# A change to a kernel

A Trainium2 kernel in raw Bass. Each change is traced through the code before it is run; then its result is given, and at the end why.

## The inputs

The reference program's inputs, by name, type and shape:

~~~text
x: float32 [2048, 512]
src: int32 [32768]
dst: int32 [32768]
edge_attr_16: float32 [32768, 16]
edge_attr_64: float32 [32768, 64]
L0_gnn_Wq: float32 [512, 512]
L0_gnn_bq: float32 [512]
L0_gnn_Wk: float32 [512, 512]
L0_gnn_bk: float32 [512]
L0_gnn_Wv: float32 [512, 512]
L0_gnn_bv: float32 [512]
L0_gnn_Wo: float32 [512, 512]
L0_gnn_bo: float32 [512]
L0_gnn_We: float32 [16, 8]
L0_gnn_be: float32 [8]
L0_mix_Wq: float32 [512, 512]
L0_mix_Wk: float32 [512, 512]
L0_mix_Wv: float32 [512, 512]
L0_mix_Wo: float32 [512, 512]
L0_mix_bo: float32 [512]
L0_mix_proj: float32 [266, 64]
L0_ffn_Wq: float32 [512, 512]
L0_ffn_Wgate: float32 [512, 4]
L0_ffn_Wk: float32 [512, 512]
L0_ffn_Wv: float32 [512, 512]
L0_ffn_Wb: float32 [512, 8]
L0_ffn_Wa: float32 [512, 8]
L0_ffn_A_log: float32 [8]
L0_ffn_dt_bias: float32 [8]
L0_ffn_Wg: float32 [512, 512]
L0_ffn_o_norm_weight: float32 [64]
L0_ffn_Wo: float32 [512, 512]
L1_gnn_W_e: float32 [64, 512]
L1_gnn_b_e: float32 [512]
L1_gnn_W1: float32 [512, 1024]
L1_gnn_b1: float32 [1024]
L1_gnn_g1: float32 [1024]
L1_gnn_beta1: float32 [1024]
L1_gnn_W2: float32 [1024, 512]
L1_gnn_b2: float32 [512]
L1_gnn_g2: float32 [512]
L1_gnn_beta2: float32 [512]
L1_gnn_eps: float32 []
L1_mix_W_qkv: float32 [1536, 512]
L1_mix_W_proj: float32 [512, 512]
L1_mix_b_proj: float32 [512]
L1_ffn_gate_weight: float32 [1, 512, 8]
L1_ffn_experts: float32 [8, 512, 512]
~~~

## The kernel

This version passes the check below. Parts that the changes do not touch are left out, as marked.

~~~python
import numpy as np
import concourse.bass as bass
from concourse import mybir
from contextlib import ExitStack
F32 = mybir.dt.float32
I32 = mybir.dt.int32
F32H = mybir.dt.float32r
BF16 = mybir.dt.bfloat16
ALU = mybir.AluOpType
AF = mybir.ActivationFunctionType
AX = mybir.AxisListType
P = 128
N, D = 2048, 512
NT = N // P
KC = D // P
H, HD = 8, 64
HV = HD + 2
G = 64
E = 32768
EC = E // P
NK = 16
HALVES = 2
GW = G // HALVES
TG = 2
EG = EC // TG + NT
# ... lines 26 to 66 left out
    at, n = {}, 0
    for name, a in parts.items():
        at[name] = (n, a.shape[1])
# ... lines 70 to 74 left out
    def up(self, by=1):
        self.total += by
        return self.sem, by
    def at(self, n):
        return self.sem, self.base + n
    def now(self):
        return self.sem, self.base + self.total
class Signals:
    def __init__(self, nc, ctx):
        self.nc, self.ctx, self.idle, self.n = nc, ctx, {"": [], "hw": [], "sw": []}, 0
    def take(self, kind=""):
        if not self.idle[kind]:
            self.n += 1
            self.idle[kind].append(Signal(self.ctx.enter_context(self.nc.semaphore(f"signal_{kind}{self.n}"))))
        return self.idle[kind].pop(0)
    def several(self, n, kind=""):
        return [self.take(kind) for _ in range(n)]
# ... lines 92 to 117 left out
def program(nc, I, const_at, out):
    PE, ACT, DVE, POOL, SP = nc.tensor, nc.scalar, nc.vector, nc.gpsimd, nc.sync
    everyone = (PE, ACT, DVE, POOL, SP)
    ctx = ExitStack()
    with ctx:
        sig = Signals(nc, ctx)
        pairs = [ctx.enter_context(nc.psum_tensor(f"bank{2 * i}", [P, 2, 512], F32)) for i in range(4)]
        bank = [pairs[i // 2][:, i % 2, :] for i in range(8)]
# ... lines 126 to 151 left out
        def tensors(s, stage):
            def sb(name, shape, dt=F32):
                return s.enter_context(nc.sbuf_tensor(f"{stage}_{name}", shape, dt))
# ... lines 155 to 160 left out
        def const(name):
            a, w = const_at[name]
            return C[:, a:a + w]
# ... lines 164 to 168 left out
        for i in range(4):
            SP.dma_start(X[:, 4 * i:4 * i + 4, :], x_tiles[:, 4 * i:4 * i + 4, :]).then_inc(*x_in[i].up(16))
            if i == 0:
                SP.dma_start(C[:, :], I["const"][:, 0:cw]).then_inc(*c_in.up(16))
# ... lines 173 to 183 left out
        sb = tensors(perf, "perf")
# ... lines 185 to 200 left out
        sb = tensors(early, "sort")
# ... lines 202 to 223 left out
        hot, run = (va2[:, i * NK * EC:(i + 1) * NK * EC].rearrange("p (b c) -> p b c", b=NK) for i in range(2))
# ... lines 225 to 253 left out
        def add_offset(first, last):
            part = rec0[:, first:last, 0:H]
            POOL.tensor_tensor(part, part, rep(be[:, :], last - first), ALU.add).then_inc(*offset.up())
# ... lines 257 to 259 left out
        def sync():
# ... lines 261 to 265 left out
            def attributes(i):
                SP.wait_ge(*turned.at(4 * (i - 1)))
# ... lines 268 to 293 left out
        def pool():
# ... lines 295 to 309 left out
            for c in range(FIRST_ROWS):
                if c % 8 == 0:
                    POOL.wait_ge(*added.at(c // 8 + 1))
# ... lines 313 to 316 left out
        def tensor():
            PE.wait_ge(*c_in.at(16))
            def edge_bias(j):
                if j == 0:
                    PE.wait_ge(*we_in.at(16 * 8))
                PE.wait_ge(*copied.at(j + 1))
                if j >= 2:
                    PE.wait_ge(*added.at(j - 1))
# ... lines 325 to 327 left out
            def squares(b):
# ... lines 329 to 333 left out
                a.then_inc(*summed.up())
# ... lines 335 to 350 left out
            for i in range(NF):
# ... lines 352 to 365 left out
                if i >= 1:
                    PE.wait_ge(*copied.at(i))
                PE.transpose(bank[2][:, 0:P], ea[:, i // 4 % 2, 8 * (i % 4):8 * (i % 4) + 8, :].rearrange("p a b -> p (a b)"),
                             ident).then_inc(*turned.up())
# ... lines 370 to 382 left out
        def scalar():
            def edge_bias(j):
                ACT.wait_ge(*biased.at(j + 1))
                ACT.activation(rec0[:, 8 * j:8 * j + 8, 0:H], bank[3 + j % 2][:, 0:64].rearrange("p (a b) -> p a b", b=H),
                               AF.Copy).then_inc(*added.up())
# ... lines 388 to 391 left out
            def gather_sums(b):
                ACT.wait_ge(*summed.at(b + 1))
                ACT.activation(sq[:, 4 * b % SQ, :], bank[5], AF.Copy).then_inc(*gathered.up())
            def set_diagonal(b):
                side, m = b // 4, b % 4
                ACT.wait_ge(*sums_turned.at(b + 1))
                ACT.activation(diag[:, side, :, 2 * m:2 * m + 2].rearrange("p (n k) i -> p n k i", n=4),
                               bank[6].rearrange("p (k n c) -> p n k c", k=4, n=4)[:, :, :, 0:2], AF.Copy,
                               scale=-0.5 * dn * dn).then_inc(*diagonal.up())
            for i in range(NF):
# ... lines 402 to 407 left out
                if i >= SQ:
                    ACT.wait_ge(*summed.at((i - SQ) // 4 + 1))
                    if (i - SQ) % 4 == 0:
                        ACT.wait_ge(*sums_turned.at((i - SQ) // 4 + 1))
                ACT.activation(sq[:, i % SQ, :], bank[i % 2], AF.Square).then_inc(*squared.up())
# ... lines 413 to 416 left out
                ACT.wait_ge(*turned.at(i + 1))
                if i >= 2:
                    ACT.wait_ge(*biased.at(i - 1))
                ACT.activation(eaT[:, i % 2, :], bank[2][:, 0:P], AF.Copy).then_inc(*copied.up())
# ... lines 421 to 525 left out
        sb = tensors(late, "mix")
# ... lines 527 to 564 left out
        def pool():
            POOL.wait_ge(*added.at(NF))
# ... lines 567 to 606 left out
        def tensor():
# ... lines 608 to 619 left out
            PE.wait_ge(*added.at(NF))
# ... lines 621 to 734 left out
        def scalar():
# ... lines 736 to 745 left out
            for n in range(NP):
# ... lines 747 to 750 left out
                for i in range(2):
                    ACT.activation(ex[:, n % 4, i, :], pairs[n % 2][:, i, 0:M], AF.Exp, bias=mk[:, t, 2 * p + i:2 * p + i + 1],
                                   scale=-1.0).then_inc(*exped.up())
            def query_exp(n):
# ... lines 755 to 760 left out
                for i in range(2):
                    ACT.activation(ex[:, n % 4, i, :], pairs[n % 2][:, i, 0:M], AF.Exp, bias=t1[:, n % 4, 1, i:i + 1],
                                   scale=-1.0).then_inc(*q_exped.up())
# ... lines 764 to 876 left out
        PER, SOME = 16, 4
# ... lines 878 to 882 left out
        bias = biased.enter_context(nc.sbuf_tensor("bias", [P, NT, HALVES, H, GW], F32))
# ... lines 884 to 887 left out
        with ExitStack() as s:
            sb = tensors(s, "bias")
            rec = sb("rec", [P, 3, PER, R0])
            hot = sb("hot", [P, 2, PER, P])
# ... lines 892 to 896 left out
            far = sb("far", [P, 2, SOME, P])
            cleared, rec1_set, apart, prepared, picked, by_pool, by_dve, summed, added = signals = sig.several(9)
            rec_in = sig.several(3, "hw")
# ... lines 900 to 902 left out
            def sync():
                for g in range(EB // PER):
                    if g >= 3:
                        SP.wait_ge(*summed.at((g - 2) * PER // TG))
                    SP.dma_start(rec[:, g % 3, :, :], table[:, g * PER:(g + 1) * PER, :]).then_inc(*rec_in[g % 3].up(16))
# ... lines 908 to 913 left out
            def scalar():
                def near(b):
                    g, ks = tiles_of(b)
                    ACT.wait_ge(*apart.at(b + 1))
                    if b * SOME >= 2 * PER:
                        ACT.wait_ge(*summed.at((b * SOME - 2 * PER + SOME) // TG))
                    ACT.activation(hot[:, g % 2, ks, :], far[:, b % 2, :, :], AF.Relu, bias=1.0, scale=-1.0
                                   ).then_inc(*prepared.up())
                for b in range(blocks):
                    g, ks = tiles_of(b)
                    ACT.wait_ge(*rec_in[g % 3].at(16 * (g // 3 + 1)))
                    if b >= 2:
                        ACT.wait_ge(*prepared.at(b - 1))
                    for k in range(SOME):
                        a = ACT.activation(far[:, b % 2, k, :], const("iota"), AF.Square,
                                           bias=rec[:, g % 3, ks.start + k, H:H + 1], scale=-1.0)
                    a.then_inc(*apart.up())
# ... lines 931 to 940 left out
            def multiply(engine, u, signal):
                i = TG * u
                g, k, q = i // PER, i % PER, i % 8
                engine.wait_ge(*picked.at(i // SOME + 1))
                if i >= 8:
                    engine.wait_ge(*summed.at((i - 8) // TG + 1))
# ... lines 947 to 950 left out
            def tensor():
                for u in range(groups):
                    i = TG * u
                    PE.wait_ge(*prepared.at(i // SOME + 1))
                    if by_vector(u):
                        PE.wait_ge(*by_dve.at(u // 5 + 1))
                    else:
                        PE.wait_ge(*by_pool.at(u - u // 5 + 1))
                    if u >= 8:
                        PE.wait_ge(*added.at(u - 7))
# ... lines 961 to 963 left out
                    a.then_inc(*summed.up())
            def vector():
                def pick(b):
                    g, ks = tiles_of(b)
                    DVE.wait_ge(*rec_in[g % 3].at(16 * (g // 3 + 1)))
                    if b * SOME >= 2 * PER:
                        DVE.wait_ge(*summed.at((b * SOME - 2 * PER + SOME) // TG))
                    DVE.tensor_tensor(col[:, g % 2, ks, :], rep(const("iota")[:, 0:GW], SOME), mid(rec[:, g % 3, ks, H + 1], GW),
                                      ALU.is_equal).then_inc(*picked.up())
# ... lines 973 to 976 left out
                for u in range(groups):
# ... lines 978 to 984 left out
                    DVE.wait_ge(*summed.at(u + 1))
                    if u >= 1:
                        DVE.wait_ge(*added.at(u))
                    DVE.tensor_tensor(flat[:, bass.ds(at, W)], flat[:, bass.ds(at, W)], bank[u % 8][:, 0:W],
                                      ALU.add).then_inc(*added.up())
# ... lines 990 to 997 left out
        with ExitStack() as s:
# ... lines 999 to 1048 left out
            def scalar():
# ... lines 1050 to 1058 left out
                def unit(u):
                    g, side, m = unit_of(u)
                    to, offset_, scale = ((qT, bq, HD ** -0.5), (kT, bk, 1.0))[side]
# ... lines 1062 to 1064 left out
                    ACT.activation(to[:, g % 2, m, :], bank[6 + u % 2][:, 0:2 * P], AF.Identity, bias=offset_[:, m:m + 1],
                                   scale=scale).then_inc(*unit_free.up())
                for u in range(8):
                    unit(u)
                for t in range(STEPS):
# ... lines 1070 to 1078 left out
                    if 1 <= t <= NT:
                        ACT.wait_ge(*turned.at(t))
# ... lines 1081 to 1098 left out
            def pool():
# ... lines 1100 to 1108 left out
                def ahead(n):
# ... lines 1110 to 1114 left out
                    if t >= 1 and n % ROWS in (2, 4, 6):
                        POOL.wait_ge(*{2: turned, 4: mixed, 6: projected}[n % ROWS].at(t))
# ... lines 1117 to 1119 left out
            def tensor():
# ... lines 1121 to 1142 left out
                for t in range(STEPS):
# ... lines 1144 to 1159 left out
                    if 1 <= t <= NT:
# ... lines 1161 to 1163 left out
                        a.then_inc(*turned.up())
# ... lines 1165 to 1167 left out
                    if 1 <= t <= NT:
                        PE.wait_ge(*pT_ready.at(t))
                        PE.wait_ge(*v_ready.at(t))
                        if t >= 3:
                            PE.wait_ge(*copied.at(t - 2))
# ... lines 1173 to 1196 left out
            def vector():
# ... lines 1198 to 1219 left out
                for t in range(STEPS):
# ... lines 1221 to 1225 left out
                    if t < NT:
# ... lines 1227 to 1233 left out
                        a.then_inc(*raw.up())
                        DVE.wait_ge(*raw.at(t + 1))
# ... lines 1236 to 1240 left out
                    if t < NT:
# ... lines 1242 to 1248 left out
                        if t >= 2:
                            DVE.wait_ge(*turned.at(t - 1))
# ... lines 1251 to 1257 left out
                    if 2 <= t < NT + 2:
                        u = t - 2
                        DVE.wait_ge(*multiplied.at(u + 1))
                        DVE.tensor_copy(sm[:, u, :], main_bank(u)[:, 0:20]).then_inc(*copied.up())
# ... lines 1262 to 1284 left out
        with ExitStack() as s:
# ... lines 1286 to 1306 left out
            product, active, squared, summed, variance, inverse, halved, scaled, placed = signals = sig.several(9)
            slots_out = sig.several(RING, "sw")
            slotg_out = sig.take("sw")
            def sync():
# ... lines 1311 to 1317 left out
                for t in range(EARLY_GATES):
                    SP.wait_ge(*active.at(3 * NT + t + 1))
                    SP.dma_start(gate_rows[t * P:(t + 1) * P, :], gates[:, t, :]).then_inc(*gates_out.up(16))
            def tensor():
                for n in range(3 * NT):
# ... lines 1323 to 1327 left out
                    if n >= BANKS:
                        PE.wait_ge(*active.at(n - BANKS + 1))
# ... lines 1330 to 1334 left out
                for t in range(EARLY_GATES):
                    n = 3 * NT + t
                    PE.wait_ge(*active.at(n - BANKS + 1))
# ... lines 1338 to 1341 left out
            def scalar():
# ... lines 1343 to 1346 left out
                ACT.activation(gt[:, 0, :, :], sm[:, :, 4:12], AF.Exp, scale=-1.0).then_inc(*beta_e.up())
                ACT.wait_ge(*size.at(1))
                ACT.activation(gt[:, 3, :, :], gt[:, 2, :, :], AF.Exp, scale=-1.0).then_inc(*soft_e.up())
# ... lines 1350 to 1353 left out
                for t in range(NT):
# ... lines 1355 to 1357 left out
                    for k in range(3):
                        n = 3 * t + k
                        ACT.wait_ge(*product.at(n + 1))
                        ACT.activation(rw[:, r, k * D:(k + 1) * D], bank[3 + n % BANKS], AF.Silu).then_inc(*active.up())
                    ACT.wait_ge(*active.at(3 * t + 2))
                    if t >= 2:
                        ACT.wait_ge(*summed.at(t - 1))
                    ACT.activation(sq[:, t % 2, :], rw[:, r, 0:2 * D], AF.Square).then_inc(*squared.up())
                for t in range(EARLY_GATES):
                    n = 3 * NT + t
                    ACT.wait_ge(*product.at(n + 1))
                    ACT.activation(gates[:, t, :], bank[3 + n % BANKS], AF.Silu).then_inc(*active.up())
            def pool():
                def put(t):
                    POOL.wait_ge(*active.at(3 * t + 3))
# ... lines 1373 to 1395 left out
            def sums(t):
                r = t % RING
                DVE.wait_ge(*squared.at(t + 1))
                DVE.tensor_reduce(ss[:, r, :], sq[:, t % 2, :].rearrange("p (h d) -> p h d", d=HD), AX.X,
                                  ALU.add).then_inc(*summed.up())
                DVE.wait_ge(*summed.at(t + 1))
                DVE.tensor_scalar(ss[:, r, :], ss[:, r, :], 1.0, 1e-6, ALU.mult, ALU.add).then_inc(*variance.up())
            def scale(t):
# ... lines 1404 to 1486 left out
        keep = layer.enter_context(nc.sbuf_tensor("keep", [P, 8 * D], F32))
        with ExitStack() as s:
# ... lines 1489 to 1532 left out
            masked, turned, kq_ready, decay_sum, decay_ready, weighed, gram, BA_ready, kd_ready, low_masked = ahead
# ... lines 1534 to 1571 left out
            for q in range(NBT):
# ... lines 1573 to 1575 left out
                for k in range(30, 0, -1):
                    at = 0.75 + (7.3 if q else 3.0) * (31 - k) / 31
                    part = at - int(at)
                    part = part + 0.5 if part < 0.18 else 0.76 + 0.66 * (part - 0.18)
# ... lines 1580 to 1602 left out
            def sync():
                for _, what, n in plan:
                    if what == "load qk":
                        if n >= 3:
                            SP.wait_ge(*turned.at(2 * (n - 3) + 2))
# ... lines 1608 to 1615 left out
                    if what == "B out":
                        SP.wait_ge(*BA_ready.at(2 * n + 2))
                        for b in range(4):
                            part = slice(32 * b, 32 * b + 32)
# ... lines 1620 to 1631 left out
                    if what == "UL in":
# ... lines 1633 to 1638 left out
                        for b in range(4):
                            part = slice(32 * b, 32 * b + 32)
                            SP.dma_start(U[part, at, :, part], block_rows(sol_u, q, tt, b)).then_inc(*ul_in[at].up(16))
# ... lines 1642 to 1650 left out
                    if what == "gate weights":
                        SP.wait_ge(*turned.at(NC))
# ... lines 1653 to 1668 left out
            def pool():
# ... lines 1670 to 1672 left out
                POOL.tensor_copy(after_half[:, :], const("after"))
                POOL.tensor_copy(mask_bits[:, 0, :], ident)
                POOL.tensor_copy(mask_bits[:, 1, :], const("outside")).then_inc(*tables.up())
# ... lines 1676 to 1702 left out
            def scalar():
# ... lines 1704 to 1706 left out
                for _, what, n in plan:
# ... lines 1708 to 1724 left out
                    if what == "kq":
                        ACT.wait_ge(*turned.at(n + 1))
# ... lines 1727 to 1757 left out
                    if what == "T copy":
                        ACT.wait_ge(*T_done.at(n + 1))
                        ACT.activation(U[0:64, t % 2, hs, 64:128], bank[3][0:64, 256:512].rearrange("p (h n) -> p h n", h=HG),
                                       AF.Copy, scale=-1.0).then_inc(*T_ready.up())
                    if what == "w":
# ... lines 1763 to 1765 left out
                        ACT.activation(flat4(w[:, :, :]), MA[:, 256:512], AF.Copy, scale=-1.0).then_inc(*w_ready.up())
            def tensor():
                PE.wait_ge(*rates_in.at(16))
                for i, c in enumerate(("upto", "ones", "after")):
                    PE.matmul(bank[i][:, 0:ST * H], const(c), gt[:, :, H:2 * H], start=True, stop=True).then_inc(*rates.up())
                PE.wait_ge(*factors.at(3))
                for _, what, n in plan:
# ... lines 1773 to 1785 left out
                    if what not in ("turn", "decay", "gram", "Z", "U", "Zb and T", "through", "solve", "sums"):
                        continue
                    if what == "Zb and T":
# ... lines 1789 to 1809 left out
                        continue
# ... lines 1811 to 1813 left out
                    ends = ((slice(0, 64), MA), (slice(64, 128), MB))
                    if what == "turn":
# ... lines 1816 to 1825 left out
                        a.then_inc(*turned.up())
# ... lines 1827 to 1839 left out
                    if what == "gram":
# ... lines 1841 to 1845 left out
                        for i in range(2):
                            for e, half in enumerate((slice(0, 64), slice(64, 128))):
# ... lines 1848 to 1908 left out
            def vector():
# ... lines 1910 to 1914 left out
                for _, what, n in plan:
# ... lines 1916 to 1936 left out
                    if what not in ("BA", "r", "state", "o"):
                        continue
# ... lines 1939 to 1997 left out
        with ExitStack() as s:
# ... lines 1999 to 2014 left out
            (first_part, mixed, squared, summed, variance, inverse, weighed, gated, ready, o_turned, oT_ready, projected,
             ended) = merged = sig.several(13)
            (stats, aggregated, variance2, inverse2, normed, shifted, begun, turned, moved, eps_set) = of_norm = sig.several(10)
            zeroed, k_done, v_done, k_ready, v_ready, kv_sum, kv_ready = of_sums = sig.several(7)
            plan = []
            for t in range(NT):
                for what, at in (("gather", -2.5), ("weigh", -0.9), ("mix", 0.0), ("square", 0.1), ("reduce", 0.22), ("pow", 0.3),
                                 ("scale", 0.45), ("turn", 0.7), ("oT", 0.8), ("project", 1.0), ("add", 1.32), ("stats", 1.34),
                                 ("pow 2", 1.4), ("norm", 1.6), ("shift", 1.7), ("store", 1.8), ("begin", 1.85), ("turn 2", 2.02),
                                 ("xnT", 2.1), ("K", 2.3), ("k", 2.55), ("V", 2.6), ("v", 2.9), ("kv", 3.3)):
                    plan.append((t + at, what, t))
# ... lines 2026 to 2028 left out
            def sync():
# ... lines 2030 to 2038 left out
                for _, what, t in plan:
# ... lines 2040 to 2042 left out
                    if what == "scale" and t == NT - 1:
# ... lines 2044 to 2048 left out
                    if what == "gather" and 4 <= t < NT - LATE_GATES:
# ... lines 2050 to 2054 left out
            def pool():
                for _, what, t in plan:
                    q = t % 4
                    if what == "gather":
# ... lines 2059 to 2091 left out
            def tensor():
# ... lines 2093 to 2097 left out
                for _, what, t in plan:
                    q = t % 4
                    if what == "turn":
# ... lines 2101 to 2116 left out
                    if what == "turn 2":
# ... lines 2118 to 2124 left out
                        a.then_inc(*turned.up())
# ... lines 2126 to 2145 left out
            def scalar():
# ... lines 2147 to 2153 left out
                for _, what, t in plan:
                    q = t % 4
                    if what == "square":
                        ACT.wait_ge(*mixed.at(t + 1))
                        ACT.activation(ab[:, q, 1, :], ab[:, q, 0, :], AF.Square).then_inc(*squared.up())
# ... lines 2159 to 2165 left out
                    if what == "begin":
# ... lines 2167 to 2169 left out
                        ACT.activation(acc[:, t, :], xn[:, t % 2, :], AF.Copy, scale=epsr[:, 0:1]).then_inc(*begun.up())
                    if what == "xnT":
                        ACT.wait_ge(*turned.at(t + 1))
# ... lines 2173 to 2182 left out
            def vector():
                DVE.wait_ge(*eps_in.at(16))
                DVE.tensor_scalar(epsr[:, :], epsr[:, :], 1.0, None, ALU.add).then_inc(*eps_set.up())
                for _, what, t in plan:
# ... lines 2187 to 2194 left out
                    if what == "reduce":
                        DVE.wait_ge(*squared.at(t + 1))
                        DVE.tensor_reduce(ss[:, q, :], ab[:, q, 1, :].rearrange("p (h d) -> p h d", d=HD), AX.X,
                                          ALU.add).then_inc(*summed.up())
                        DVE.wait_ge(*summed.at(t + 1))
# ... lines 2200 to 2202 left out
                    if what == "scale":
# ... lines 2204 to 2218 left out
                    if what == "norm":
                        DVE.wait_ge(*inverse2.at(t + 1))
                        if t >= 2:
                            DVE.wait_ge(*turned.at(t - 1))
# ... lines 2223 to 2233 left out
                for p_ in range(KC):
                    for j in range(2):
                        half, at = slice(j * HD, (j + 1) * HD), (p_ % 2 * 2 + j) * HV
# ... lines 2237 to 2244 left out
        rec = keep[:, 0:3 * PER * R1].rearrange("p (a k w) -> p a k w", a=3, k=PER)
        table = sorted_edge.rearrange("(p n) w -> p n w", p=P)
        rec_in = sig.several(3, "hw")
        with ExitStack() as s:
# ... lines 2249 to 2253 left out
            rec2 = sb("rec", [P, RB, R1])
            sc_edge, attr_in = sig.several(CB, "sw"), sig.several(CB, "hw")
            extra_in, blanked = of_edges = sig.several(2)
            (offset, q_done, q_ready, product, plus, inverse, normed, o_turned, oT_ready, projected,
             ended) = signals = sig.several(11)
            plan = []
            for i in range(NT):
                plan.append((i - 8 if i < 4 else i - 3.75, "Q", i))
                plan.append((i - 7.5 if i < 4 else i - 3.4, "q", i))
            for t in range(NT):
                for what, at in (("product", 0.0), ("o", 0.25), ("turn", 1.1), ("oT", 1.2), ("project", 1.5), ("add", 1.95)):
                    plan.append((t + at, what, t))
            plan.sort(key=lambda x: x[0])
            def sync():
# ... lines 2268 to 2277 left out
                for g in range(3):
                    SP.dma_start(rec[:, g, :, :], table[:, g * PER:(g + 1) * PER, :]).then_inc(*rec_in[g].up(16))
# ... lines 2280 to 2292 left out
            def tensor():
                PE.wait_ge(*late_in.at(32))
                for _, what, t in plan:
# ... lines 2296 to 2312 left out
                    if what == "turn":
# ... lines 2314 to 2348 left out
                        DVE.wait_ge(*inverse.at(t + 1))
                        if t >= 2:
                            DVE.wait_ge(*o_turned.at(t - 1))
                        DVE.tensor_tensor(o[:, t % 2, :].rearrange("p (a h d) -> p a h d", a=2, h=4), sums[:, :, :, 0:HD],
                                          r3.unsqueeze(3).broadcast_to([P, 2, 4, HD]), ALU.mult).then_inc(*normed.up())
                    if what == "add":
                        DVE.wait_ge(*projected.at(t + 1))
                        DVE.wait_ge(*offset.at(t + 1))
                        DVE.tensor_tensor(X[:, t, :], X[:, t, :], bank[7], ALU.add).then_inc(*ended.up())
            sync()
            pool()
            tensor()
            scalar()
            vector()
            meet(everyone, ("", signals + of_edges), ("hw", [late_in, bo_in] + attr_in), ("sw", sc_edge))
        layer.close()
        w1 = conv_layer.enter_context(nc.sbuf_tensor("mlp_w1", [P, KC, 2 * D], F32))
        w2 = keep[:, :].rearrange("p (c n) -> p c n", c=2 * KC)
        vec = conv_layer.enter_context(nc.sbuf_tensor("mlp_vec", [P, 6, 2 * KC], F32))
        wg = conv_layer.enter_context(nc.sbuf_tensor("wg3", [P, KC, FE], F32))
        w1_in, w2_in, vec_in, wg_in = sig.several(4, "hw")
        with ExitStack() as s:
            sb = tensors(s, "conv")
            we = sb("we", [P, D])
            HALF = PER // 2
            hot = sb("hot", [P, 2, PER, P], F32H)
            src = sb("src", [P, 4, 2, D])
# ... lines 2376 to 2397 stand in the diff
            def sync():
                for j in range(2):
                    SP.dma_start(we[64 * j:64 * j + 64, :], I["L1_gnn_W_e"]).then_inc(*we_in.up(16))
# ... lines 2401 to 2407 stand in the diff
                    if g == 4:
                        SP.dma_start(w1[:, :, :], rows(I["L1_gnn_W1"])).then_inc(*w1_in.up(16))
                        with nc.allow_non_contiguous_dma(reason="small columns"):
                            for i, (n, w) in enumerate((("b1", 8), ("g1", 8), ("beta1", 8), ("b2", 4), ("g2", 4), ("beta2", 4))):
                                SP.dma_start(vec[:, i, 0:w], I["L1_gnn_" + n].rearrange("(c p) -> p c", p=P)).then_inc(*vec_in.up(16))
                        SP.dma_start(wg[:, :, :], rows(I["L1_ffn_gate_weight"][0])).then_inc(*wg_in.up(16))
            def pool():
                for _, what, n in plan:
                    if what == "gather":
                        g, k = n // HALF, 2 * (n % HALF)
                        POOL.wait_ge(*rec_in[g % 3].at(16 * (g // 3 + 1)))
                        if n >= 4:
                            POOL.wait_ge(*raw.at(n - 3))
                        for j in range(2):
                            POOL.indirect_dma_start(
                                out=src[:, n % 4, j, :], out_offset=None, in_=xn_rows,
                                in_offset=bass.IndirectOffsetOnAxis(ap=rec[:, g % 3, k + j, 65:66].bitcast(I32), axis=0)
                            ).then_inc(*src_in[n % 4].up(16))
# ... lines 2426 to 2432 stand in the diff
                        PE.wait_ge(*packed.at(g + 1))
                        if n >= 3:
                            PE.wait_ge(*raw.at(n - 2))
                        PE.transpose(bank[2 + 2 * q][:, 0:P], att[:, g % 2, k // 2, :], ident).then_inc(*turned.up())
                    if what == "edge":
                        PE.wait_ge(*copied.at(n + 1))
                        for j in range(2):
                            half = slice(64 * j, 64 * j + 64)
                            a = PE.matmul(bank[2 + 2 * q + j][:, :], eT[half, q, :], we[half, :], start=True, stop=True)
# ... lines 2442 to 2448 stand in the diff
                            for j in range(2):
                                a = PE.matmul(bank[n % 2][:, :], hot[:, g % 2, k + j, :].bitcast(F32), msg[:, q, j, :],
                                              start=j == 0, stop=j == 1)
# ... lines 2452 to 2465 stand in the diff
                        if n >= 2:
                            ACT.wait_ge(*turned.at((n - 1) * HALF))
                        ACT.activation(att[:, n % 2, :, :].rearrange("p h (j w) -> p (h j) w", j=2), rec[:, n % 3, :, 0:64],
                                       AF.Copy).then_inc(*packed.up())
                    if what == "eT":
                        ACT.wait_ge(*turned.at(n + 1))
                        if n >= 3:
                            ACT.wait_ge(*edge_part.at(n - 2))
                        ACT.activation(eT[:, q, :], bank[2 + 2 * q][:, 0:P], AF.Copy).then_inc(*copied.up())
                    if what == "relu":
                        ACT.wait_ge(*raw.at(n + 1))
# ... lines 2477 to 2487 stand in the diff
                        g, ks = i // PER, slice(i % PER, i % PER + SOME)
                        DVE.wait_ge(*rec_in[g % 3].at(16 * (g // 3 + 1)))
# ... lines 2490 to 2496 stand in the diff
                        if n >= 3:
                            DVE.wait_ge(*summed.at(n - 2))
# ... lines 2499 to 2507 stand in the diff
                            _, starts = nc.values_load_multi_w_load_instructions(
                                bucket[0:1, 1, n:n + 4], engines=(mybir.EngineType.DVE,), min_val=0, max_val=(NT - 1) * D,
                                skip_runtime_bounds_check_because="the sort has bounded them")
                        at = starts[n % 4]
                        DVE.wait_ge(*summed.at(n + 1))
                        if n >= 1:
                            DVE.wait_ge(*added.at(n))
                        DVE.tensor_tensor(flat[:, bass.ds(at, D)], flat[:, bass.ds(at, D)], bank[n % 2][:, :],
                                          ALU.add).then_inc(*added.up())
            sync()
            pool()
            tensor()
            scalar()
            vector()
            meet(everyone, ("", signals), ("hw", [we_in] + rec_in), ("sw", src_in))
        layer = conv_layer
        NB = N // 512
        mlp = ExitStack()
        sb = tensors(mlp, "mlp")
        hT = sb("hT", [P, KC, N])
        h1 = sb("h1", [P, 2 * KC, N])
        outs = (2 * KC, KC)
        st = [sb(f"st{i}", [P, outs[i], NB, 6]) for i in range(2)]
        mv = [sb(f"mv{i}", [P, outs[i], 2]) for i in range(2)]
        turned, by_act, by_dve, back, ended = moves = sig.several(5)
        product, biased, stats, aggregated, variance, inverse, own, factors, activated = layers = [sig.several(2) for _ in range(9)]
# ... lines 2534 to 2547 left out
        def weights(x):
            if x < 4:
                for sign in (by_act, by_dve):
# ... lines 2551 to 2572 left out
        def columns(nb):
            return slice(nb * 512, (nb + 1) * 512)
        def moved(t):
            return (by_act, by_dve)[t % 2].at(t // 2 + 1)
        def tensor():
            def turn(nb):
                for t in range(4 * nb, 4 * nb + 4):
# ... lines 2580 to 2583 left out
                    a.then_inc(*turned.up())
            turn(0)
            turn(1)
            PE.wait_ge(*w1_in.at(16))
            for i in range(2 * KC * NB):
# ... lines 2589 to 2598 left out
                if i + 2 < NB:
                    turn(i + 2)
# ... lines 2601 to 2664 left out
        def scalar():
            for t in range(0, NT, 2):
                ACT.wait_ge(*turned.at(t + 1))
                ACT.activation(hT[:, :, t * P:(t + 1) * P], bank[4 + t % 4].rearrange("p (c n) -> p c n", c=KC),
                               AF.Copy).then_inc(*by_act.up())
            ACT.wait_ge(*vec_in.at(96))
            for i in range(2):
                def activate(m, part=slice(0, N)):
                    ACT.wait_ge(*factors[i].at(m + 1))
                    ACT.activation(dst[i][:, m, part], dst[i][:, m, part], AF.Silu, bias=mv[i][:, m, 0:1],
                                   scale=mv[i][:, m, 1:2]).then_inc(*activated[i].up())
                for n in range(outs[i] * NB):
                    m, nb = n // NB, n % NB
                    ACT.wait_ge(*product[i].at(n + 1))
                    ACT.activation(dst[i][:, m, columns(nb)], bank[4 * i + n % 4], AF.Identity,
                                   bias=vec[:, 3 * i, m:m + 1]).then_inc(*biased[i].up())
# ... lines 2681 to 2696 left out
        def vector():
            for t in range(1, NT, 2):
                DVE.wait_ge(*turned.at(t + 1))
                DVE.tensor_copy(hT[:, :, t * P:(t + 1) * P], bank[4 + t % 4].rearrange("p (c n) -> p c n", c=KC)
                                ).then_inc(*by_dve.up())
# ... lines 2702 to 2706 left out
            for i in range(2):
                v = 3 * i
                for n in range(outs[i] * NB):
# ... lines 2710 to 2715 left out
                    if nb < NB - 1:
                        continue
# ... lines 2718 to 2762 left out
        with ExitStack() as s:
# ... lines 2764 to 2777 left out
            (own, by_partition, over_all, equals, counted_equals, chosen, counted, marked, weighed, told, numbered,
             cleared) = signals = sig.several(12)
# ... lines 2780 to 2782 left out
            turned, xT_ready, product, ye_ready = of_experts = sig.several(4)
            def pool():
# ... lines 2785 to 2790 left out
                def bring(t):
                    if t >= 4:
                        POOL.wait_ge(*turned.at(t - 3))
# ... lines 2794 to 2808 left out
            def tensor():
# ... lines 2810 to 2825 left out
                def turn(t):
# ... lines 2827 to 2831 left out
                    a.then_inc(*turned.up())
                turn(0)
                turn(1)
                for t in range(NT):
# ... lines 2836 to 2844 left out
                    if t + 2 < NT:
                        turn(t + 2)
            def scalar():
                ACT.wait_ge(*xn_kept.now())
                for t in range(NT):
                    ACT.wait_ge(*turned.at(t + 1))
# ... lines 2851 to 2859 left out
            def vector():
# ... lines 2861 to 2869 left out
                for i in range(ROUNDS):
                    now, after = held[:, i % 2, :, :], held[:, (i + 1) % 2, 0, :]
                    k = ROUNDS - 1 - i
                    digits = const("digits")[:, 3 * k:3 * k + 3].unsqueeze(2).broadcast_to([P, 3, FE])
# ... lines 2874 to 2886 left out
                DVE.tensor_tensor(V["win"], V["g"], mid(least, NT), ALU.is_equal).then_inc(*equals.up())
# ... lines 2888 to 2912 left out
                step(DVE.tensor_tensor(hot_hi[:, :, :], rep(const("iota")[:, 0:NT], NT), mid(hi_f[:, :], NT), ALU.is_equal))
                DVE.tensor_tensor(found[:, :, 0, :], hot_hi[:, :, :], mid(const("number"), NT), ALU.mult)
                DVE.tensor_tensor(found[:, :, 1, :], hot_hi[:, :, :], mid(w_of[:, :], NT), ALU.mult).then_inc(*weighed.up())
                for i in range(4):
                    DVE.tensor_tensor(hot_lo[:, 4 * i:4 * i + 4, :], rep(const("iota"), 4), mid(lo_f[:, 4 * i:4 * i + 4], P),
                                      ALU.is_equal).then_inc(*marked.up())
# ... lines 2919 to 2934 left out
            meet(everyone, ("", signals + of_experts), ("hw", ew_in + [x_kept, x_out, xn_kept]), ("sw", xe_in + ye_out))
        mlp.close()
        layer.close()
def kernel(**inputs):
# ... lines 2939 to 2943 left out
    for name, a in list(inputs.items()) + [("const", table), ("L0_mix_projT", np.asarray(inputs["L0_mix_proj"]).T),
# ... lines 2945 to 2956 left out
~~~

## The check

Each version is built for the chip and then run in the instruction-level simulator with its race detector on. The run must end, and the outputs must be finite and agree with the reference within bounds. A version can fail by a data race, a semaphore race, a deadlock, NaN or inf, wrong values, a read of memory that it has not written, or a refusal by the build. The simulator fills memory that was never written with NaN and refuses most reads of bytes that still belong to an earlier tile.

## Change 1, to the kernel above

~~~diff
--- before.py
+++ after.py
@@ -2376,22 +2376,36 @@
             msg = sb("msg", [P, 3, 2, D])
             high, low = (sb(n, [P, 2, 2, D], F32H) for n in ("high", "low"))
             eT = sb("eT", [P, 3, P])
+            far = sb("far", [P, 2, SOME, P])
             att = sb("att", [P, 2, HALF, P])
             flat = acc[:, :, :].rearrange("p t d -> p (t d)")
             we_in = sig.take("hw")
             src_in = sig.several(4, "sw")
-            packed, prepared, turned, copied, edge_part, raw, active, lowered, summed, added = signals = sig.several(10)
+            (packed, by_act, by_dve, apart, turned, copied, edge_part, raw, active, lowered, summed,
+             added) = signals = sig.several(12)
+            USED = (E - 1 + NT * (TG * P - 1)) // (TG * P)
+            EVERY = 3
             def in_halves(n):
-                return n % 4 == 1
+                return n % EVERY == 1
+            def on_scalar(b):
+                return b % 2 == 0
+            def scalars(b):
+                return sum(on_scalar(x) for x in range(b))
+            def hot_ready(b):
+                return by_act.at(scalars(b) + 1) if on_scalar(b) else by_dve.at(b - scalars(b) + 1)
             plan = []
-            for n in range(EG):
-                for what, at in (("gather", -3.9), ("turn", -3.05), ("eT", -2.9), ("edge", -2.15), ("raw", -1.8), ("relu", -1.25),
+            for n in range(USED):
+                for what, at in (("gather", -3.9), ("turn", -3.5), ("eT", -3.4), ("edge", -2.15), ("raw", -1.8), ("relu", -1.25),
                                  ("sum", 0.0), ("add", 0.6)):
                     plan.append((n + at, what, n))
                 if in_halves(n):
                     plan.append((n - 0.7, "low", n))
-                if n % 2 == 0:
+                if n % 2 == 0 and not on_scalar(n // 2):
                     plan.append((n - 2.2, "hot", n // 2))
+                if n % 2 == 0 and on_scalar(n // 2):
+                    plan.append((n - 3.9, "far", (n // 2, 0)))
+                    plan.append((n - 2.9, "far", (n // 2, 1)))
+                    plan.append((n - 2.1, "near", n // 2))
                 if n % HALF == 0:
                     plan.append((n - 3.0, "pack", n // HALF))
             plan.sort(key=lambda x: x[0])
@@ -2401,7 +2415,9 @@
                 for g in range(3, EG // HALF):
                     n = (g - 2) * HALF
                     SP.wait_ge(*packed.at(g - 2))
-                    SP.wait_ge(*prepared.at(2 * n // SOME))
+                    b = 2 * n // SOME
+                    SP.wait_ge(*by_act.at(scalars(b)))
+                    SP.wait_ge(*by_dve.at(b - scalars(b)))
                     for q in range(4):
                         SP.wait_ge(*src_in[q].at(32 * len(range(q, n, 4))))
                     SP.dma_start(rec[:, g % 3, :, :], table[:, g * PER:(g + 1) * PER, :]).then_inc(*rec_in[g % 3].up(16))
@@ -2426,7 +2442,7 @@
             def tensor():
                 PE.wait_ge(*we_in.at(32))
                 for _, what, n in plan:
-                    if what in ("hot", "pack"):
+                    if what in ("hot", "far", "near", "pack"):
                         continue
                     g, k, q = n // HALF, 2 * (n % HALF), n % 3
                     if what == "turn":
@@ -2442,7 +2458,7 @@
                         a.then_inc(*edge_part.up())
                     if what == "sum":
                         PE.wait_ge(*active.at(n + 1))
-                        PE.wait_ge(*prepared.at(2 * n // SOME + 1))
+                        PE.wait_ge(*hot_ready(n // 2))
                         if n >= 2:
                             PE.wait_ge(*added.at(n - 1))
                         if not in_halves(n):
@@ -2452,14 +2468,37 @@
                             a.then_inc(*summed.up())
                             continue
                         for j in range(2):
-                            PE.matmul(bank[n % 2][:, :], hot[:, g % 2, k + j, :], high[:, n // 4 % 2, j, :], start=j == 0, stop=False)
-                        PE.wait_ge(*lowered.at(n // 4 + 1))
+                            PE.matmul(bank[n % 2][:, :], hot[:, g % 2, k + j, :], high[:, n // EVERY % 2, j, :], start=j == 0,
+                                      stop=False)
+                        PE.wait_ge(*lowered.at(n // EVERY + 1))
                         for j in range(2):
-                            a = PE.matmul(bank[n % 2][:, :], hot[:, g % 2, k + j, :], low[:, n // 4 % 2, j, :], start=False,
+                            a = PE.matmul(bank[n % 2][:, :], hot[:, g % 2, k + j, :], low[:, n // EVERY % 2, j, :], start=False,
                                           stop=j == 1)
                         a.then_inc(*summed.up())
             def scalar():
                 for _, what, n in plan:
+                    if what == "far":
+                        b, part = n
+                        i = SOME * b
+                        g = i // PER
+                        if part == 0:
+                            ACT.wait_ge(*rec_in[g % 3].at(16 * (g // 3 + 1)))
+                            if scalars(b) >= 2:
+                                ACT.wait_ge(*by_act.at(scalars(b) - 1))
+                        for k in range(2 * part, 2 * part + 2):
+                            a = ACT.activation(far[:, scalars(b) % 2, k, :], const("iota"), AF.Square,
+                                               bias=rec[:, g % 3, i % PER + k, 64:65], scale=-1.0)
+                        a.then_inc(*apart.up())
+                        continue
+                    if what == "near":
+                        i = SOME * n
+                        g, ks = i // PER, slice(i % PER, i % PER + SOME)
+                        ACT.wait_ge(*apart.at(2 * scalars(n) + 2))
+                        if i >= 2 * PER:
+                            ACT.wait_ge(*summed.at((i - 2 * PER + SOME) // 2))
+                        ACT.activation(hot[:, g % 2, ks, :], far[:, scalars(n) % 2, :, :], AF.Relu, bias=1.0, scale=-1.0
+                                       ).then_inc(*by_act.up())
+                        continue
                     q = n % 3
                     if what == "pack":
                         ACT.wait_ge(*rec_in[n % 3].at(16 * (n // 3 + 1)))
@@ -2477,11 +2516,13 @@
                         if not in_halves(n):
                             ACT.activation(msg[:, q, :, :], msg[:, q, :, :], AF.Relu).then_inc(*active.up())
                             continue
-                        if n >= 8:
-                            ACT.wait_ge(*summed.at(n - 7))
-                        ACT.activation(high[:, n // 4 % 2, :, :], msg[:, q, :, :], AF.Relu).then_inc(*active.up())
+                        if n >= 2 * EVERY:
+                            ACT.wait_ge(*summed.at(n - 2 * EVERY + 1))
+                        ACT.activation(high[:, n // EVERY % 2, :, :], msg[:, q, :, :], AF.Relu).then_inc(*active.up())
             def vector():
                 for _, what, n in plan:
+                    if what in ("far", "near"):
+                        continue
                     q = n % 3
                     if what == "hot":
                         i = SOME * n
@@ -2490,7 +2531,7 @@
                         if i >= 2 * PER:
                             DVE.wait_ge(*summed.at((i - 2 * PER + SOME) // 2))
                         DVE.tensor_tensor(hot[:, g % 2, ks, :], rep(const("iota"), SOME), mid(rec[:, g % 3, ks, 64], P),
-                                          ALU.is_equal).then_inc(*prepared.up())
+                                          ALU.is_equal).then_inc(*by_dve.up())
                     if what == "raw":
                         DVE.wait_ge(*edge_part.at(n + 1))
                         DVE.wait_ge(*src_in[n % 4].at(32 * (n // 4 + 1)))
@@ -2499,9 +2540,10 @@
                         DVE.tensor_tensor(msg[:, q, :, :], pairs[1 + q][:, :, :], src[:, n % 4, :, :], ALU.add).then_inc(*raw.up())
                     if what == "low":
                         DVE.wait_ge(*active.at(n + 1))
-                        if n >= 8:
-                            DVE.wait_ge(*summed.at(n - 7))
-                        DVE.scalar_tensor_tensor(low[:, n // 4 % 2, :, :], msg[:, q, :, :], 0.0, high[:, n // 4 % 2, :, :].bitcast(F32),
+                        if n >= 2 * EVERY:
+                            DVE.wait_ge(*summed.at(n - 2 * EVERY + 1))
+                        DVE.scalar_tensor_tensor(low[:, n // EVERY % 2, :, :], msg[:, q, :, :], 0.0,
+                                                 high[:, n // EVERY % 2, :, :].bitcast(F32),
                                                  ALU.max, ALU.subtract).then_inc(*lowered.up())
                     if what == "add":
                         if n % 4 == 0:
~~~

### Trace

1. Hunks in order.
 - Setup: adds `far` [P,2,4,128] F32. `prepared` becomes `by_act`/`by_dve`, and `apart` is new. `USED` replaces `EG` in the plan. `EVERY = 3` moves `in_halves`. Plan times of "turn" (-3.05 to -3.5) and "eT" (-2.9 to -3.4) move. "far" and "near" entries are new, and "hot" is restricted to odd blocks.
 - `sync`: the `prepared` wait becomes two waits.
 - `tensor`: skips "far"/"near"; "sum" waits `hot_ready`; slots of `high`/`low` use `n // EVERY`.
 - `scalar`: new "far" and "near" branches; wait for `high` changes.
 - `vector`: skips "far"/"near"; "hot" increments `by_dve`; "low" slots change.

2. `USED` = (32767 + 16·255)//256 = 36847//256 = 143, while EG = 128 + 16 = 144. Could 144 groups be needed? Sixteen buckets padded to 256 add at most 4080 rows, and the total is a multiple of 256, so at most (32768 + 3840)/256 = 143 groups hold edges. How the sort lays them out is in left out lines; if groups are packed from 0, group 143 is empty. The last load `bucket[0:1, 1, n:n + 4]` at n=140 covers 140 to 143.

3. Tuples in the plan: "far" carries `(n // 2, 0)`. Does any engine do arithmetic on it? POOL touches `n` only under "gather". PE continues before `g, k, q`. ACT handles both before `q = n % 3`. DVE continues first. The sort key is `x[0]`, so tuples are never compared.

4. Block counts. Blocks b = 0, 2, 4... go to ACT, with `scalars(b)` = b/2 for even b and (b+1)/2 for odd b. `hot_ready(0)` is `by_act.at(1)`, `hot_ready(1)` is `by_dve.at(1)`, `hot_ready(2)` is `by_act.at(2)`. The last group 142 has block 71, odd: `by_dve.at(71-36+1)` = 36, and DVE makes blocks 1,3..71, which are 36. Counts agree.

5. `sync`: for g=3, n=8, b=4, waits `by_act.at(2)` and `by_dve.at(2)`, the four blocks of load 0. For g=17, n=120, b=60, waits 30 and 30. "far" reads of `rec` column 64 finish before "near" because of `apart.at(2 * scalars(n) + 2)`, so `by_act` covers them. No overwrite of `rec` under a reader.

6. `far` buffer: the third user, b=4, has s=2 and waits `by_act.at(1)`, the "near" of s=0 that read slot 0. Two increments of `apart` per block make `at(2s+2)` exact. The "near" write of `hot` at i=32 waits `summed.at(2)`, groups 0 and 1, the readers of tiles 0 to 3 in slot 0. The formula is right. Its values are Relu(1 - (dst - iota)²), which is 1 on equality and 0 for other whole numbers. The output is `hot` in F32H, and SBUF operands with a [P,1] bias are legal for ScalarE, as the Trainium skill's ScalarE page describes scale and bias.

7. `EVERY = 3`: halves groups are 1, 4, 7, ..., 142. `lowered.at(n // 3 + 1)` gives 1, 2, 3, ..., 48, one "low" each. The slot is `n // 3 % 2`; n=7 reuses the slot of n=1 and waits `summed.at(2)`, which includes sum 1. The next `raw` on the same `msg` slot waits `summed.at(n - 2)`, and that sum waited `lowered`, so the DVE read is over. Closed.

8. The moved times. Plan entries around n=0 in order: gather(0) and far(0,0) at -3.9, turn(0) at -3.5, eT(0) at -3.4, pack(0) at -3.0, far(0,1) at -2.9 (gather(1) also at -2.9), near(0) at -2.1. The pack line `plan.append((n - 3.0, "pack", n // HALF))` is unchanged. Each engine walks this one list. Is the ACT order of eT and pack still workable?

9. ACT's order for this start is far(0,0), eT(0), pack(0). The branch eT issues `ACT.wait_ge(*turned.at(n + 1))`, i.e. `turned` at 1. PE raises `turned` in `PE.transpose(bank[2 + 2 * q][:, 0:P], att[:, g % 2, k // 2, :], ident).then_inc(*turned.up())`, preceded by `PE.wait_ge(*packed.at(g + 1))`, i.e. `packed` at 1. `packed` is raised only by the "pack" activation on ACT, which follows eT(0) in the same instruction stream. The Trainium skill's overview gives each engine its own instruction stream, and its PSUM page calls the ScalarE queue strict FIFO, so pack(0) cannot pass the blocked wait.

10. Does an earlier increment break the circle? `packed` and `turned` are taken afresh by `sig.several(12)`, and `at` adds the base to the count, so earlier users of a semaphore do not count. PE's turn(0) is its first planned item, so no other transpose raises `turned` first. In the old list turn(0) stood at -3.05, pack(0) at -3.0 and eT(0) at -2.9, so ACT packed before waiting; the new -3.4 reverses that pair.

11. The same reversal recurs at n=8: eT(8) at 4.6 and pack(1) at 5.0. The circle does not depend on timing or data.

12. Remaining: `far` adds 2·4·128·4 = 4096 bytes per partition, small growth; the total cannot be formed. "hot" in `vector` still waits `rec_in` and `summed`.

13. Weighing: counts, slots and `rec` reuse close. The certain fault is the wait circle of ACT eT(0), PE turn(0) and ACT pack(0), met at the start of this stage on every schedule. Forecast: the version stops in a deadlock.

Verdict before the run: it deadlocks (chance of passing: 2 in 100).

### Result

The version deadlocked.

~~~text
DeadlockException: Deadlock detected!
simulate(): machine quiescent with 35 timeline(s) still parked — deadlock:
  core 0 I-27379: parked on SemWait { wait: SyncWait { sync_type: semaphore, id: 150, ant_name: Some("signal_51"), wait_mode: sem_ge_imm, wait_value: Some(145), wait_reg: None }, receive_overhead_ns: 0 }
  core 0 I-27534: parked on SemWait { wait: SyncWait { sync_type: semaphore, id: 157, ant_name: Some("signal_58"), wait_mode: sem_ge_imm, wait_value: Some(82), wait_reg: None }, receive_overhead_ns: 8 }
  core 0 I-28645: parked on SemWait { wait: SyncWait { sync_type: semaphore, id: 150, ant_name: Some("signal_51"), wait_mode: sem_ge_imm, wait_value: Some(145), wait_reg: None }, receive_overhead_ns: 29 }
  core 0 I-30360: parked on SemWait { wait: SyncWait { sync_type: semaphore, id: 154, ant_name: Some("signal_55"), wait_mode: sem_ge_imm, wait_value: Some(82), wait_reg: None }, receive_overhead_ns: 8 }
[cut]
~~~

## Trying a fix

Steps 8 to 10 found it. By order and count, `signal_55` at 82 is likely `turned.at(1)` in ACT's eT(0), and `signal_51` at 145, twice, `packed.at(1)` in SP and PE. The repair must put pack before its group's eT; moving pack keeps the earlier turns.

~~~diff
--- before.py
+++ after.py
@@ -2408,5 +2408,5 @@
                     plan.append((n - 2.1, "near", n // 2))
                 if n % HALF == 0:
-                    plan.append((n - 3.0, "pack", n // HALF))
+                    plan.append((n - 3.6, "pack", n // HALF))
             plan.sort(key=lambda x: x[0])
             def sync():
~~~

At -3.6 every pack precedes turn at -3.5 and eT at -3.4, at group 0 and each eighth group after it. The pack then waits only for its `rec` load and for turns of an older `att` slot, all earlier in the plan. No count or space changes. What remains is what the deadlock may have hidden: the layout behind `USED`, the left-out lines, and the accuracy with `EVERY = 3`. Chance of passing: 88 in 100.

The patched version passed the check.

The run confirms the new order. It is no chip run, and it shows no layout beyond the checked input. The patch cures the fault at every pack, adds no wait and gives up no part of the change; no other printed place needs mending. The forecast's "all earlier in the plan" is false of the `rec` load, which SP issues in its own loop over `g`. Naming the signals was a guess at left-out lines.

## Why change 1 failed

The deciding rule is in the code: PE, ACT, DVE and POOL each issue their part of the plan in its one order, so within one engine's part a moved entry must stay behind every entry that it waits for, directly or through another engine. Before the change turn stood at -3.05, pack at -3.0 and eT at -2.9, which kept the pair on ACT in order.

A chip would hang too (not run): the PSUM page calls the ScalarE queue strict FIFO, and nothing else raises `packed`.

The trace in hindsight. Step 9 decided it, with the order set out in step 8. Step 10 ruled out an earlier increment. One sentence of step 8 is too wide: "Each engine walks this one list" does not hold for SP, whose `sync` loops over `g`; the circle does not rest on it. The recounts agree: 36847 // 256 = 143; 36 blocks by DVE with block 71 last; 48 groups in halves; waits of 30 and 30 for g = 17; 4096 bytes for `far`.

Step 2 left open, on unprinted sort lines, whether the groups are packed from 0. The patched version keeps `USED` and passed, so 143 groups suffice for the checked input. The space total, left unformed in step 12, also fits, since that version keeps `far`. Its pass likewise agrees with the closures of steps 4 to 7 in the simulator.

To carry over. When a shared plan list sets the issue order of several engines and some entries are moved, compare each moved consumer's time with its producers' times on the same engine, including producers reached through another engine's wait. Here that pair was eT and pack on ACT, linked through PE's turn.
